# RWKV block: layernorm, WKV time mixing and gated feed-forward

A Trainium2 kernel in Tile, and a series of changes to it. Each change is traced through the code, then its result is given.

The kernel walks 16 tiles of 512 time steps; `attention` does layernorm, time mixing, the WKV scans and the second layernorm, and `ffn` runs the gate, two hidden layers and the output projection. Both are generators, and the main loop advances `attention(i + 1)` by one step after each step of `ffn(i)`, so vector and scalar work is interleaved with matmuls. Feed-forward activations are kept as F32R high and low parts that accumulate into one PSUM tile, and `compare` records in `rounded` whether any weight changed when it was stored as F32R. If one did, `general_block` recomputes everything in F32 under `tc.If(count > 0)`. Tiles come from tagged pools, so order rests on tracked data dependencies and on the release of slots within each tag.

## The inputs

The reference program's inputs, by name, type and shape:

~~~text
L0_attn_x: float32 [2, 4096, 256]
L0_attn_time_mix_k: float32 [256]
L0_attn_time_mix_v: float32 [256]
L0_attn_time_mix_r: float32 [256]
L0_attn_W_k: float32 [256, 256]
L0_attn_W_v: float32 [256, 256]
L0_attn_W_r: float32 [256, 256]
L0_attn_W_o: float32 [256, 256]
L0_attn_time_decay: float32 [256]
L0_attn_time_first: float32 [256]
L0_ffn_w1_w: float32 [1024, 256]
L0_ffn_w1_s: float32 [1024]
L0_ffn_w2_w: float32 [1024, 256]
L0_ffn_w2_s: float32 [1024]
L0_ffn_h1_w: float32 [1024, 1024]
L0_ffn_h1_s: float32 [1024]
L0_ffn_h2_w: float32 [1024, 1024]
L0_ffn_h2_s: float32 [1024]
L0_ffn_w3_w: float32 [256, 1024]
L0_ffn_w3_s: float32 [256]
~~~

## The kernel

This version passes the check below.

~~~python
from contextlib import ExitStack
import concourse.bass as bass
import concourse.tile as tile
from concourse import mybir
from concourse._compat import with_exitstack
F32 = mybir.dt.float32
F32R = mybir.dt.float32r
AF = mybir.ActivationFunctionType
ALU = mybir.AluOpType
P = 128
B, T, D, HID = 2, 4096, 256, 1024
TS = 512
ND = D // P
NH = HID // P
NT = T // TS
PIECE = 512
LN_EPS = 1e-5
NEG_CLAMP = -30.0
WKV_EPS = 1e-9
LOG_ZERO = -3.0e38
MK, MV, MR, DECAY, FIRST, S3 = (ND * n for n in range(6))
S1, S2, SH1, SH2 = (6 * ND + NH * n for n in range(4))
NVEC = 6 * ND + 4 * NH
@with_exitstack
def tile_rwkv_block(
    ctx: ExitStack,
    tc: tile.TileContext,
    x: bass.AP,
    vecs: bass.AP,
    w_attn: bass.AP,
    w1: bass.AP,
    w2: bass.AP,
    h1: bass.AP,
    h2: bass.AP,
    w3: bass.AP,
    out: bass.AP,
):
    nc = tc.nc
    flags = ctx.enter_context(tc.tile_pool(name="flags", bufs=1))
    with ExitStack() as inner:
        inexact = split_block(inner, tc, flags, x, vecs, w_attn, w1, w2, h1, h2, w3, out)
    count = nc.values_load(inexact, min_val=0, max_val=1)
    with tc.If(count > 0):
        with ExitStack() as inner:
            general_block(inner, tc, x, vecs, w_attn, w1, w2, h1, h2, w3, out)
def split_block(ctx, tc, flags, x, vecs, w_attn, w1, w2, h1, h2, w3, out):
    nc = tc.nc
    tensor, vector, scalar = nc.tensor, nc.vector, nc.scalar
    const = ctx.enter_context(tc.tile_pool(name="const", bufs=1))
    xpool = ctx.enter_context(tc.tile_pool(name="x", bufs=3))
    wide = ctx.enter_context(tc.tile_pool(name="wide", bufs=4))
    one = ctx.enter_context(tc.tile_pool(name="one", bufs=1))
    tmp = ctx.enter_context(tc.tile_pool(name="tmp", bufs=3))
    hid = ctx.enter_context(tc.tile_pool(name="hid", bufs=16))
    stream = ctx.enter_context(tc.tile_pool(name="stream", bufs=3))
    dram = ctx.enter_context(tc.tile_pool(name="dram", bufs=1, space=bass.MemoryType.DRAM))
    ps_attn = ctx.enter_context(tc.tile_pool(name="ps_attn", bufs=3, space=bass.MemoryType.PSUM))
    ps_ffn = ctx.enter_context(tc.tile_pool(name="ps_ffn", bufs=5, space=bass.MemoryType.PSUM))
    tiles = [(b, n) for b in range(B) for n in range(NT)]
    def hbm(t, b, n):
        return t[b, :, n * TS : (n + 1) * TS].rearrange("(h p) t -> p h t", p=P)
    def parts(i):
        n = 2 if i == 0 else 1
        return [slice(k * TS // n, (k + 1) * TS // n) for k in range(n)]
    def load_x(i):
        x_sb = xpool.tile([P, ND, TS], F32, tag="x", name="x_sb")
        for p, queue in zip(parts(i), (nc.sync, nc.scalar)):
            queue.dma_start(out=x_sb[:, :, p], in_=hbm(x, *tiles[i])[:, :, p])
        return x_sb
    loaded = {0: load_x(0)}
    vec = const.tile([P, NVEC], F32, name="vec")
    nc.sync.dma_start(out=vec, in_=vecs)
    wa_sb = const.tile([P, 4, ND, D], F32, name="wa_sb")
    nc.sync.dma_start(out=wa_sb, in_=w_attn)
    w1_sb = const.tile([P, ND, HID], F32R, name="w1_sb")
    w2_sb = const.tile([P, ND, HID], F32R, name="w2_sb")
    h1_sb = const.tile([P, NH, HID], F32R, name="h1_sb")
    w3_sb = const.tile([P, NH, D], F32R, name="w3_sb")
    h2_hbm = dram.tile([NH, P, NH, P], F32R, name="h2_hbm")
    for sb, src in ((w1_sb, w1), (w2_sb, w2), (h1_sb, h1)):
        nc.gpsimd.dma_start(out=sb, in_=src)
    for f in range(NH):
        nc.gpsimd.dma_start(out=h2_hbm[f], in_=h2[:, :, f * P : (f + 1) * P])
    nc.gpsimd.dma_start(out=w3_sb, in_=w3)
    mean_w = const.tile([P, P], F32, name="mean_w")
    vector.memset(mean_w, 1.0 / D)
    eps = const.tile([P, 1], F32, name="eps")
    vector.memset(eps, LN_EPS)
    unmix = const.tile([P, 3 * ND], F32, name="unmix")
    vector.tensor_scalar(unmix, vec[:, 0 : 3 * ND], -1.0, 1.0, ALU.mult, ALU.add)
    prev = const.tile([P, ND, 1], F32, name="prev")
    log_max = const.tile([P, ND], F32, name="log_max")
    numer = const.tile([P, ND], F32, name="numer")
    pieces = []
    for sb, src in ((w1_sb, w1), (w2_sb, w2), (h1_sb, h1), (w3_sb, w3)):
        n = src.shape[1] * src.shape[2] // PIECE
        sb, src = (t.rearrange("p a b -> p (a b)") for t in (sb, src))
        pieces += [(sb[:, k * PIECE : (k + 1) * PIECE], src[:, k * PIECE : (k + 1) * PIECE]) for k in range(n)]
    rounded = const.tile([P, len(pieces) + NH * (NH * P // PIECE)], F32, name="rounded")
    found = iter(range(rounded.shape[1]))
    def compare(kept, given, shape):
        raw = tmp.tile(shape, F32, tag="full", name="raw")
        nc.sync.dma_start(out=raw, in_=given)
        j = next(found)
        vector.scalar_tensor_tensor(
            raw, raw, 1.0, kept.bitcast(F32), ALU.mult, ALU.not_equal, accum_out=rounded[:, j : j + 1]
        )
    def col(base, j):
        return vec[:, base + j : base + j + 1]
    def product(psum, weights, src):
        n = len(src)
        for c in range(n):
            tensor.matmul(psum, weights(c), src[c], start=c == 0, stop=c == n - 1)
    def split_product(psum, weights, src):
        n = len(src)
        for c in range(n):
            hi, lo = src[c]
            tensor.matmul(psum, weights(c), hi, start=c == 0, stop=False)
            tensor.matmul(psum, weights(c), lo, start=False, stop=c == n - 1)
    def layernorm(src, xc, parts):
        both = one.tile([P, TS], F32, tag="both", name="both")
        mean = ps_attn.tile([P, TS], F32, tag="pa", name="mean")
        for p in parts:
            vector.tensor_tensor(both[:, p], src[:, 0, p], src[:, 1, p], ALU.add)
            tensor.matmul(mean[:, p], mean_w, both[:, p], start=True, stop=True)
        for p in parts:
            for h in range(ND):
                vector.tensor_tensor(xc[:, h, p], src[:, h, p], mean[:, p], ALU.subtract)
        yield
        sq = wide.tile([P, ND, TS], F32, tag="wide", name="sq")
        var = ps_attn.tile([P, TS], F32, tag="pa", name="var")
        rstd = one.tile([P, TS], F32, tag="both", name="rstd")
        for p in parts:
            scalar.activation(sq[:, :, p], xc[:, :, p], AF.Square)
            vector.tensor_tensor(sq[:, 0, p], sq[:, 0, p], sq[:, 1, p], ALU.add)
            tensor.matmul(var[:, p], mean_w, sq[:, 0, p], start=True, stop=True)
        for p in parts:
            scalar.activation(rstd[:, p], var[:, p], AF.Sqrt, bias=eps)
        yield
        for p in parts:
            vector.reciprocal(rstd[:, p], rstd[:, p])
            for h in range(ND):
                vector.tensor_tensor(xc[:, h, p], xc[:, h, p], rstd[:, p], ALU.mult)
        yield
    def wkv(h, k, v, ps_r, y, parts, first):
        w, u = col(DECAY, h), col(FIRST, h)
        lm = one.tile([P, TS + 1], F32, tag="lm", name="lm")
        num = one.tile([P, TS + 1], F32, tag="num", name="num")
        if first:
            vector.memset(lm[:, 0:1], LOG_ZERO)
            vector.memset(num[:, 0:1], 0.0)
        else:
            vector.tensor_copy(lm[:, 0:1], log_max[:, h : h + 1])
            vector.tensor_copy(num[:, 0:1], numer[:, h : h + 1])
        def after(p):
            return slice(p.start + 1, p.stop + 1)
        sc = one.tile([P, 2, TS], F32, tag="sc", name="sc")
        so = one.tile([P, 2, TS], F32, tag="so", name="so")
        for p in parts:
            vector.tensor_tensor_scan(
                lm[:, after(p)], w.to_broadcast([P, p.stop - p.start]), k[:, p], lm[:, p.start : p.start + 1],
                ALU.add, ALU.max,
            )
            vector.scalar_tensor_tensor(sc[:, 1, p], lm[:, p], w, k[:, p], ALU.add, ALU.subtract)
            vector.tensor_scalar(sc[:, 0, p], sc[:, 1, p], NEG_CLAMP, 0.0, ALU.max, ALU.min)
            vector.tensor_scalar(sc[:, 1, p], sc[:, 1, p], 0.0, -NEG_CLAMP, ALU.max, ALU.min)
            scalar.activation(sc[:, 0, p], sc[:, 0, p], AF.Exp)
            scalar.activation(sc[:, 1, p], sc[:, 1, p], AF.Exp, scale=-1.0)
            vector.scalar_tensor_tensor(so[:, 1, p], k[:, p], u, lm[:, p], ALU.add, ALU.subtract)
            vector.tensor_scalar(so[:, 1, p], so[:, 1, p], NEG_CLAMP, -NEG_CLAMP, ALU.max, ALU.min)
        vector.tensor_copy(log_max[:, h : h + 1], lm[:, TS:])
        r = one.tile([P, TS], F32, tag="r", name="r")
        for p in parts:
            scalar.activation(so[:, 0, p], so[:, 1, p], AF.Sigmoid, scale=-1.0)
            scalar.activation(so[:, 1, p], so[:, 1, p], AF.Sigmoid)
            scalar.activation(r[:, p], ps_r[:, p], AF.Sigmoid)
        yield
        for p in parts:
            vector.tensor_tensor(sc[:, 1, p], sc[:, 1, p], v[:, p], ALU.mult)
            vector.tensor_tensor_scan(
                num[:, after(p)], sc[:, 0, p], sc[:, 1, p], num[:, p.start : p.start + 1], ALU.mult, ALU.add
            )
        vector.tensor_copy(numer[:, h : h + 1], num[:, TS:])
        yield
        for p in parts:
            vector.tensor_tensor(so[:, 0, p], so[:, 0, p], num[:, p], ALU.mult)
            vector.tensor_tensor(so[:, 1, p], so[:, 1, p], v[:, p], ALU.mult)
        yield
        for p in parts:
            vector.tensor_tensor(so[:, 0, p], so[:, 0, p], so[:, 1, p], ALU.add)
            vector.tensor_tensor(y[:, h, p], so[:, 0, p], r[:, p], ALU.mult)
        yield
    def attention(i, got):
        first, ps_of = tiles[i][1] == 0, parts(i)
        x_sb = loaded.pop(i)
        if i + 1 < len(tiles):
            loaded[i + 1] = load_x(i + 1)
        xn = one.tile([P, ND, TS + 1], F32, tag="xn", name="xn")
        if first:
            vector.memset(xn[:, :, 0:1], 0.0)
        else:
            vector.tensor_copy(xn[:, :, 0:1], prev)
        yield from layernorm(x_sb, xn[:, :, 1:], ps_of)
        vector.tensor_copy(prev, xn[:, :, TS:])
        mixed = []
        for m in range(3):
            mx = wide.tile([P, ND, TS], F32, tag="wide", name="mx")
            for p in ps_of:
                for h in range(ND):
                    j = m * ND + h
                    vector.tensor_scalar(mx[:, h, p], xn[:, h, p], unmix[:, j : j + 1], None, ALU.mult)
                    vector.scalar_tensor_tensor(
                        mx[:, h, p], xn[:, h, p.start + 1 : p.stop + 1], vec[:, j : j + 1], mx[:, h, p],
                        ALU.mult, ALU.add,
                    )
            mixed.append(mx)
            yield
        y = wide.tile([P, ND, TS], F32, tag="wide", name="y")
        for h in range(ND):
            kvr = []
            for m, name in enumerate("kvr"):
                ps = ps_attn.tile([P, TS], F32, tag="pa", name="ps_" + name)
                sb = ps if name == "r" else one.tile([P, TS], F32, tag=name, name=name)
                for p in ps_of:
                    product(
                        ps[:, p],
                        lambda c, m=m: wa_sb[:, m, c, h * P : (h + 1) * P],
                        [mixed[m][:, c, p] for c in range(ND)],
                    )
                    if name != "r":
                        scalar.activation(sb[:, p], ps[:, p], AF.Copy)
                kvr.append(sb)
            yield
            yield from wkv(h, *kvr, y, ps_of, first)
        for h in range(ND):
            ps = ps_attn.tile([P, TS], F32, tag="pa", name="ps_o")
            for p in ps_of:
                product(
                    ps[:, p],
                    lambda c: wa_sb[:, 3, c, h * P : (h + 1) * P],
                    [y[:, c, p] for c in range(ND)],
                )
                vector.tensor_tensor(x_sb[:, h, p], x_sb[:, h, p], ps[:, p], ALU.add)
        yield
        x2 = wide.tile([P, ND, TS], F32, tag="wide", name="x2")
        yield from layernorm(x_sb, x2, ps_of)
        x2_hi = one.tile([P, ND, TS], F32R, tag="x2_hi", name="x2_hi")
        x2_lo = one.tile([P, ND, TS], F32R, tag="x2_lo", name="x2_lo")
        for p in ps_of:
            scalar.activation(x2_hi[:, :, p], x2[:, :, p], AF.Copy)
            vector.tensor_tensor(x2_lo[:, :, p], x2[:, :, p], x2_hi[:, :, p].bitcast(F32), ALU.subtract)
        got[i] = (x_sb, [(x2_hi[:, c, :], x2_lo[:, c, :]) for c in range(ND)])
    def hidden():
        return (
            hid.tile([P, TS], F32R, tag="hi", name="hi"),
            hid.tile([P, TS], F32R, tag="lo", name="lo"),
        )
    def ffn(i, x1, x2):
        if i > 0:
            for kept, given in pieces[2 * (i - 1) : 2 * i]:
                compare(kept, given, [P, PIECE])
        ha = []
        for f in range(NH):
            fs = slice(f * P, (f + 1) * P)
            pa = ps_ffn.tile([P, TS], F32, tag="pf", name="pa")
            split_product(pa, lambda c: w1_sb[:, c, fs], x2)
            pb = ps_ffn.tile([P, TS], F32, tag="pf", name="pb")
            split_product(pb, lambda c: w2_sb[:, c, fs], x2)
            full = tmp.tile([P, TS], F32, tag="full", name="gated")
            scalar.activation(full, pa, AF.Silu, scale=col(S1, f))
            vector.scalar_tensor_tensor(full, pb, col(S2, f), full, ALU.mult, ALU.mult)
            hi, lo = hidden()
            scalar.activation(hi, full, AF.Copy)
            vector.tensor_tensor(lo, full, hi.bitcast(F32), ALU.subtract)
            ha.append((hi, lo))
            yield
        for layer, scales in enumerate((SH1, SH2)):
            src, ha = ha, []
            for f in range(NH):
                fs = slice(f * P, (f + 1) * P)
                if layer == 1:
                    block = stream.tile([P, NH, P], F32R, tag="h2", name="h2_sb")
                    nc.sync.dma_start(out=block.bitcast(F32), in_=h2_hbm[f].bitcast(F32))
                ps = ps_ffn.tile([P, TS], F32, tag="pf", name="ph")
                split_product(ps, lambda c: block[:, c, :] if layer else h1_sb[:, c, fs], src)
                hi, lo = hidden()
                scalar.activation(hi, ps, AF.Gelu, scale=col(scales, f))
                full = tmp.tile([P, TS], F32, tag="full", name="full")
                scalar.activation(full, ps, AF.Gelu, scale=col(scales, f))
                vector.tensor_tensor(lo, full, hi.bitcast(F32), ALU.subtract)
                ha.append((hi, lo))
                if layer == 1 and i == f + 1:
                    n = PIECE // P
                    for c in range(0, NH, n):
                        compare(block[:, c : c + n, :], h2[:, c : c + n, fs], [P, n, P])
                yield
        for h in range(ND):
            ps = ps_ffn.tile([P, TS], F32, tag="pf", name="po")
            split_product(ps, lambda c: w3_sb[:, c, h * P : (h + 1) * P], ha)
            vector.scalar_tensor_tensor(
                x1[:, h, :], ps, col(S3, h), x1[:, h, :], ALU.mult, ALU.add
            )
            yield
        nc.sync.dma_start(out=hbm(out, *tiles[i]), in_=x1)
    got = {}
    for _ in attention(0, got):
        pass
    for i in range(len(tiles)):
        ahead = attention(i + 1, got) if i + 1 < len(tiles) else iter(())
        for _ in ffn(i, *got.pop(i)):
            next(ahead, None)
        for _ in ahead:
            pass
        if i == NH:
            assert len(pieces) <= 2 * (len(tiles) - 1)
    total = flags.tile([P, 1], F32, name="total")
    vector.tensor_reduce(total, rounded, mybir.AxisListType.X, ALU.add)
    everywhere = ps_attn.tile([P, 1], F32, tag="pa", name="everywhere")
    tensor.matmul(everywhere, mean_w, total, start=True, stop=True)
    inexact = flags.tile([P, 1], mybir.dt.int32, name="inexact")
    vector.tensor_scalar(inexact, everywhere, 0.0, None, ALU.is_gt)
    return inexact[0:1, 0:1]
def general_block(
    ctx: ExitStack,
    tc: tile.TileContext,
    x: bass.AP,
    vecs: bass.AP,
    w_attn: bass.AP,
    w1: bass.AP,
    w2: bass.AP,
    h1: bass.AP,
    h2: bass.AP,
    w3: bass.AP,
    out: bass.AP,
):
    nc = tc.nc
    tensor, vector, scalar = nc.tensor, nc.vector, nc.scalar
    const = ctx.enter_context(tc.tile_pool(name="const", bufs=1))
    xpool = ctx.enter_context(tc.tile_pool(name="x", bufs=2))
    wide = ctx.enter_context(tc.tile_pool(name="wide", bufs=4))
    one = ctx.enter_context(tc.tile_pool(name="one", bufs=1))
    two = ctx.enter_context(tc.tile_pool(name="two", bufs=2))
    hid = ctx.enter_context(tc.tile_pool(name="hid", bufs=2))
    ps_attn = ctx.enter_context(tc.tile_pool(name="ps_attn", bufs=3, space=bass.MemoryType.PSUM))
    ps_ffn = ctx.enter_context(tc.tile_pool(name="ps_ffn", bufs=5, space=bass.MemoryType.PSUM))
    tiles = [(b, n) for b in range(B) for n in range(NT)]
    def hbm(t, b, n):
        return t[b, :, n * TS : (n + 1) * TS].rearrange("(h p) t -> p h t", p=P)
    def load_x(i):
        x_sb = xpool.tile([P, ND, TS], F32, tag="x", name="x_sb")
        nc.sync.dma_start(out=x_sb, in_=hbm(x, *tiles[i]))
        return x_sb
    loaded = {0: load_x(0)}
    vec = const.tile([P, NVEC], F32, name="vec")
    nc.sync.dma_start(out=vec, in_=vecs)
    wa_sb = const.tile([P, 4, ND, D], F32, name="wa_sb")
    nc.sync.dma_start(out=wa_sb, in_=w_attn)
    w1_sb = const.tile([P, ND, HID], F32, name="w1_sb")
    w2_sb = const.tile([P, ND, HID], F32, name="w2_sb")
    h1_sb = const.tile([P, NH, HID], F32, name="h1_sb")
    h2_sb = const.tile([P, NH, HID], F32, name="h2_sb")
    w3_sb = const.tile([P, NH, D], F32, name="w3_sb")
    for sb, src in ((w1_sb, w1), (w2_sb, w2), (h1_sb, h1), (h2_sb, h2), (w3_sb, w3)):
        nc.sync.dma_start(out=sb, in_=src)
    mean_w = const.tile([P, P], F32, name="mean_w")
    vector.memset(mean_w, 1.0 / D)
    eps = const.tile([P, 1], F32, name="eps")
    vector.memset(eps, LN_EPS)
    unmix = const.tile([P, 3 * ND], F32, name="unmix")
    vector.tensor_scalar(unmix, vec[:, 0 : 3 * ND], -1.0, 1.0, ALU.mult, ALU.add)
    prev = const.tile([P, ND, 1], F32, name="prev")
    log_max = const.tile([P, ND], F32, name="log_max")
    numer = const.tile([P, ND], F32, name="numer")
    def col(base, j):
        return vec[:, base + j : base + j + 1]
    def product(psum, weights, src):
        n = len(src)
        for c in range(n):
            tensor.matmul(psum, weights(c), src[c], start=c == 0, stop=c == n - 1)
    def layernorm(src, dst, xc):
        mean = ps_attn.tile([P, TS], F32, tag="pa", name="mean")
        product(mean, lambda c: mean_w, [src[:, h, :] for h in range(ND)])
        for h in range(ND):
            vector.tensor_tensor(xc[:, h, :], src[:, h, :], mean, ALU.subtract)
        yield
        sq = wide.tile([P, ND, TS], F32, tag="wide", name="sq")
        scalar.activation(sq, xc, AF.Square)
        var = ps_attn.tile([P, TS], F32, tag="pa", name="var")
        product(var, lambda c: mean_w, [sq[:, h, :] for h in range(ND)])
        rstd = one.tile([P, TS], F32, tag="rstd", name="rstd")
        scalar.activation(rstd, var, AF.Sqrt, bias=eps)
        yield
        vector.reciprocal(rstd, rstd)
        for h in range(ND):
            vector.tensor_tensor(dst[:, h, :], xc[:, h, :], rstd, ALU.mult)
        yield
    def wkv(h, k, v, r, y, first):
        w, u = col(DECAY, h), col(FIRST, h)
        lm = one.tile([P, TS + 1], F32, tag="lm", name="lm")
        num = one.tile([P, TS + 1], F32, tag="num", name="num")
        if first:
            vector.memset(lm[:, 0:1], LOG_ZERO)
            vector.memset(num[:, 0:1], 0.0)
        else:
            vector.tensor_copy(lm[:, 0:1], log_max[:, h : h + 1])
            vector.tensor_copy(num[:, 0:1], numer[:, h : h + 1])
        vector.tensor_tensor_scan(
            lm[:, 1:], w.to_broadcast([P, TS]), k, lm[:, 0:1], ALU.add, ALU.max
        )
        vector.tensor_copy(log_max[:, h : h + 1], lm[:, TS:])
        old, new = lm[:, :TS], lm[:, 1:]
        sc = two.tile([P, 2, TS], F32, tag="sc", name="sc")
        vector.scalar_tensor_tensor(sc[:, 0, :], old, w, new, ALU.add, ALU.subtract)
        vector.tensor_tensor(sc[:, 1, :], k, new, ALU.subtract)
        vector.tensor_scalar(sc, sc, NEG_CLAMP, None, ALU.max)
        scalar.activation(sc, sc, AF.Exp)
        peak = one.tile([P, TS], F32, tag="peak", name="peak")
        vector.scalar_tensor_tensor(peak, k, u, old, ALU.add, ALU.max)
        so = two.tile([P, 2, TS], F32, tag="sc", name="so")
        vector.tensor_tensor(so[:, 0, :], old, peak, ALU.subtract)
        vector.scalar_tensor_tensor(so[:, 1, :], k, u, peak, ALU.add, ALU.subtract)
        vector.tensor_scalar(so, so, NEG_CLAMP, None, ALU.max)
        scalar.activation(so, so, AF.Exp)
        yield
        vector.tensor_tensor(sc[:, 1, :], sc[:, 1, :], v, ALU.mult)
        vector.tensor_tensor_scan(
            num[:, 1:], sc[:, 0, :], sc[:, 1, :], num[:, 0:1], ALU.mult, ALU.add
        )
        vector.tensor_copy(numer[:, h : h + 1], num[:, TS:])
        den = one.tile([P, TS], F32, tag="den", name="den")
        vector.tensor_tensor(den, so[:, 0, :], so[:, 1, :], ALU.add)
        vector.tensor_scalar(den, den, WKV_EPS, None, ALU.add)
        yield
        vector.reciprocal(den, den)
        vector.tensor_tensor(so[:, 0, :], so[:, 0, :], num[:, :TS], ALU.mult)
        vector.tensor_tensor(so[:, 1, :], so[:, 1, :], v, ALU.mult)
        yield
        vector.tensor_tensor(so[:, 0, :], so[:, 0, :], so[:, 1, :], ALU.add)
        vector.tensor_tensor(so[:, 0, :], so[:, 0, :], den, ALU.mult)
        vector.tensor_tensor(y[:, h, :], so[:, 0, :], r, ALU.mult)
        yield
    def attention(i, got):
        first = tiles[i][1] == 0
        x_sb = loaded.pop(i)
        if i + 1 < len(tiles):
            loaded[i + 1] = load_x(i + 1)
        xn = one.tile([P, ND, TS + 1], F32, tag="xn", name="xn")
        if first:
            vector.memset(xn[:, :, 0:1], 0.0)
        else:
            vector.tensor_copy(xn[:, :, 0:1], prev)
        xc = wide.tile([P, ND, TS], F32, tag="wide", name="xc")
        yield from layernorm(x_sb, xn[:, :, 1:], xc)
        vector.tensor_copy(prev, xn[:, :, TS:])
        mixed = []
        for m in range(3):
            mx = wide.tile([P, ND, TS], F32, tag="wide", name="mx")
            for h in range(ND):
                j = m * ND + h
                part = one.tile([P, TS], F32, tag="part", name="part")
                vector.tensor_scalar(part, xn[:, h, :TS], unmix[:, j : j + 1], None, ALU.mult)
                vector.scalar_tensor_tensor(
                    mx[:, h, :], xn[:, h, 1:], vec[:, j : j + 1], part, ALU.mult, ALU.add
                )
            mixed.append([mx[:, h, :] for h in range(ND)])
            yield
        y = wide.tile([P, ND, TS], F32, tag="wide", name="y")
        for h in range(ND):
            kvr = []
            for m, name in enumerate("kvr"):
                ps = ps_attn.tile([P, TS], F32, tag="pa", name="ps_" + name)
                product(ps, lambda c, m=m: wa_sb[:, m, c, h * P : (h + 1) * P], mixed[m])
                sb = one.tile([P, TS], F32, tag=name, name=name)
                scalar.activation(sb, ps, AF.Sigmoid if name == "r" else AF.Copy)
                kvr.append(sb)
            yield
            yield from wkv(h, *kvr, y, first)
        x1 = two.tile([P, ND, TS], F32, tag="x1", name="x1")
        for h in range(ND):
            ps = ps_attn.tile([P, TS], F32, tag="pa", name="ps_o")
            product(
                ps,
                lambda c: wa_sb[:, 3, c, h * P : (h + 1) * P],
                [y[:, c, :] for c in range(ND)],
            )
            vector.tensor_tensor(x1[:, h, :], x_sb[:, h, :], ps, ALU.add)
        yield
        x2 = one.tile([P, ND, TS], F32, tag="x2", name="x2")
        yield from layernorm(x1, x2, x2)
        got[i] = (x1, x2)
    def ffn(i, x1, x2):
        src = [x2[:, c, :] for c in range(ND)]
        ha = hid.tile([P, NH, TS], F32, tag="hid", name="ha")
        for f in range(NH):
            fs = slice(f * P, (f + 1) * P)
            pa = ps_ffn.tile([P, TS], F32, tag="pf", name="pa")
            product(pa, lambda c: w1_sb[:, c, fs], src)
            pb = ps_ffn.tile([P, TS], F32, tag="pf", name="pb")
            product(pb, lambda c: w2_sb[:, c, fs], src)
            gate = two.tile([P, TS], F32, tag="gate", name="gate")
            scalar.activation(gate, pa, AF.Silu, scale=col(S1, f))
            vector.scalar_tensor_tensor(ha[:, f, :], pb, col(S2, f), gate, ALU.mult, ALU.mult)
            yield
        for weights, scales in ((h1_sb, SH1), (h2_sb, SH2)):
            src = [ha[:, c, :] for c in range(NH)]
            ha = hid.tile([P, NH, TS], F32, tag="hid", name="ha")
            for f in range(NH):
                ps = ps_ffn.tile([P, TS], F32, tag="pf", name="ph")
                product(ps, lambda c: weights[:, c, f * P : (f + 1) * P], src)
                scalar.activation(ha[:, f, :], ps, AF.Gelu, scale=col(scales, f))
                yield
        src = [ha[:, c, :] for c in range(NH)]
        for h in range(ND):
            ps = ps_ffn.tile([P, TS], F32, tag="pf", name="po")
            product(ps, lambda c: w3_sb[:, c, h * P : (h + 1) * P], src)
            vector.scalar_tensor_tensor(
                x1[:, h, :], ps, col(S3, h), x1[:, h, :], ALU.mult, ALU.add
            )
            yield
        nc.sync.dma_start(out=hbm(out, *tiles[i]), in_=x1)
    got = {}
    for _ in attention(0, got):
        pass
    for i in range(len(tiles)):
        ahead = attention(i + 1, got) if i + 1 < len(tiles) else iter(())
        for _ in ffn(i, *got.pop(i)):
            next(ahead, None)
        for _ in ahead:
            pass
def kernel(**inputs):
    import numpy as _np
    import concourse.bacc as _bacc
    import concourse.tile as _tile
    from concourse.bass_utils import run_bass_kernel_spmd as _run
    given = {k: _np.asarray(v) for k, v in inputs.items()}
    def vector(name):
        return given[name].reshape(-1, P).T
    def weights(name):
        w = given[name]
        return w.T.reshape(-1, P, w.shape[0]).transpose(1, 0, 2)
    arrays = {
        "x": given["L0_attn_x"].transpose(0, 2, 1),
        "vecs": _np.concatenate(
            [vector("L0_attn_time_" + n) for n in ("mix_k", "mix_v", "mix_r", "decay", "first")]
            + [vector(f"L0_ffn_{n}_s") for n in ("w3", "w1", "w2", "h1", "h2")],
            axis=1,
        ),
        "w_attn": _np.stack([weights("L0_attn_W_" + n) for n in "kvro"], axis=1),
    }
    for n in ("w1", "w2", "h1", "h2", "w3"):
        arrays[n] = weights(f"L0_ffn_{n}_w")
    arrays = {f"in_{n}": _np.ascontiguousarray(a) for n, a in arrays.items()}
    nc = _bacc.Bacc("TRN2", target_bir_lowering=False, num_devices=1)
    args = [nc.dram_tensor(n, a.shape, F32, kind="ExternalInput").ap() for n, a in arrays.items()]
    args.append(nc.dram_tensor("out", (B, D, T), F32, kind="ExternalOutput").ap())
    with _tile.TileContext(nc) as tc:
        tile_rwkv_block(tc, *args)
    r = _run(nc, [arrays], core_ids=[0])
    return _np.ascontiguousarray(_np.asarray(r.results[0]["out"]).transpose(0, 2, 1))
~~~

## The check

Each version is built for the chip and then run in the instruction-level simulator with its race detector on. The run must end, and the outputs must be finite and agree with the reference within bounds. A version can fail by a data race (a PSUM bank conflict among them), a semaphore race, a deadlock, NaN or inf, wrong values, a read of memory that it has not written, or a refusal by the build. The simulator fills memory that was never written with NaN and refuses most reads of bytes that still belong to an earlier tile. Tile gives a tile its slot at its first write; tiles of one tag take their slots in the order in which the code first writes them, while other ready work may be reordered; a deadlock over slots is found when the kernel is built.

## Change 1, to the kernel above

~~~diff
--- before.py
+++ after.py
@@ -64,7 +64,7 @@
         return [slice(k * TS // n, (k + 1) * TS // n) for k in range(n)]
     def load_x(i):
         x_sb = xpool.tile([P, ND, TS], F32, tag="x", name="x_sb")
-        for p, queue in zip(parts(i), (nc.sync, nc.scalar)):
+        for p, queue in zip(parts(i), (nc.sync, nc.scalar) if i == 0 else (nc.gpsimd,)):
             queue.dma_start(out=x_sb[:, :, p], in_=hbm(x, *tiles[i])[:, :, p])
         return x_sb
     loaded = {0: load_x(0)}
@@ -84,6 +84,8 @@
     nc.gpsimd.dma_start(out=w3_sb, in_=w3)
     mean_w = const.tile([P, P], F32, name="mean_w")
     vector.memset(mean_w, 1.0 / D)
+    mean_wr = const.tile([P, P], F32R, name="mean_wr")
+    scalar.activation(mean_wr, mean_w, AF.Copy)
     eps = const.tile([P, 1], F32, name="eps")
     vector.memset(eps, LN_EPS)
     unmix = const.tile([P, 3 * ND], F32, name="unmix")
@@ -100,7 +102,7 @@
     found = iter(range(rounded.shape[1]))
     def compare(kept, given, shape):
         raw = tmp.tile(shape, F32, tag="full", name="raw")
-        nc.sync.dma_start(out=raw, in_=given)
+        nc.gpsimd.dma_start(out=raw, in_=given)
         j = next(found)
         vector.scalar_tensor_tensor(
             raw, raw, 1.0, kept.bitcast(F32), ALU.mult, ALU.not_equal, accum_out=rounded[:, j : j + 1]
@@ -117,12 +119,22 @@
             hi, lo = src[c]
             tensor.matmul(psum, weights(c), hi, start=c == 0, stop=False)
             tensor.matmul(psum, weights(c), lo, start=False, stop=c == n - 1)
-    def layernorm(src, xc, parts):
+    def split(hi, lo, full):
+        scalar.activation(hi, full, AF.Copy)
+        vector.tensor_tensor(lo, full, hi.bitcast(F32), ALU.subtract)
+    def average(psum, both, busy):
+        if busy:
+            pieces = one.tile([P, 2, TS], F32R, tag="so", name="sums")
+            split(pieces[:, 0, :], pieces[:, 1, :], both)
+            split_product(psum, lambda c: mean_wr, [(pieces[:, 0, :], pieces[:, 1, :])])
+        else:
+            tensor.matmul(psum, mean_w, both, start=True, stop=True)
+    def layernorm(src, xc, parts, busy):
         both = one.tile([P, TS], F32, tag="both", name="both")
         mean = ps_attn.tile([P, TS], F32, tag="pa", name="mean")
         for p in parts:
             vector.tensor_tensor(both[:, p], src[:, 0, p], src[:, 1, p], ALU.add)
-            tensor.matmul(mean[:, p], mean_w, both[:, p], start=True, stop=True)
+            average(mean[:, p], both[:, p], busy)
         for p in parts:
             for h in range(ND):
                 vector.tensor_tensor(xc[:, h, p], src[:, h, p], mean[:, p], ALU.subtract)
@@ -133,7 +145,7 @@
         for p in parts:
             scalar.activation(sq[:, :, p], xc[:, :, p], AF.Square)
             vector.tensor_tensor(sq[:, 0, p], sq[:, 0, p], sq[:, 1, p], ALU.add)
-            tensor.matmul(var[:, p], mean_w, sq[:, 0, p], start=True, stop=True)
+            average(var[:, p], sq[:, 0, p], busy)
         for p in parts:
             scalar.activation(rstd[:, p], var[:, p], AF.Sqrt, bias=eps)
         yield
@@ -190,18 +202,21 @@
             vector.tensor_tensor(so[:, 0, p], so[:, 0, p], so[:, 1, p], ALU.add)
             vector.tensor_tensor(y[:, h, p], so[:, 0, p], r[:, p], ALU.mult)
         yield
-    def attention(i, got):
-        first, ps_of = tiles[i][1] == 0, parts(i)
+    def normalise(i):
         x_sb = loaded.pop(i)
         if i + 1 < len(tiles):
             loaded[i + 1] = load_x(i + 1)
         xn = one.tile([P, ND, TS + 1], F32, tag="xn", name="xn")
-        if first:
+        if tiles[i][1] == 0:
             vector.memset(xn[:, :, 0:1], 0.0)
         else:
             vector.tensor_copy(xn[:, :, 0:1], prev)
-        yield from layernorm(x_sb, xn[:, :, 1:], ps_of)
+        yield from layernorm(x_sb, xn[:, :, 1:], parts(i), i > 0)
         vector.tensor_copy(prev, xn[:, :, TS:])
+        normal[i] = (x_sb, xn)
+    def attention(i):
+        first, ps_of = tiles[i][1] == 0, parts(i)
+        x_sb, xn = normal.pop(i)
         mixed = []
         for m in range(3):
             mx = wide.tile([P, ND, TS], F32, tag="wide", name="mx")
@@ -243,12 +258,11 @@
                 vector.tensor_tensor(x_sb[:, h, p], x_sb[:, h, p], ps[:, p], ALU.add)
         yield
         x2 = wide.tile([P, ND, TS], F32, tag="wide", name="x2")
-        yield from layernorm(x_sb, x2, ps_of)
+        yield from layernorm(x_sb, x2, ps_of, i > 0)
         x2_hi = one.tile([P, ND, TS], F32R, tag="x2_hi", name="x2_hi")
         x2_lo = one.tile([P, ND, TS], F32R, tag="x2_lo", name="x2_lo")
         for p in ps_of:
-            scalar.activation(x2_hi[:, :, p], x2[:, :, p], AF.Copy)
-            vector.tensor_tensor(x2_lo[:, :, p], x2[:, :, p], x2_hi[:, :, p].bitcast(F32), ALU.subtract)
+            split(x2_hi[:, :, p], x2_lo[:, :, p], x2[:, :, p])
         got[i] = (x_sb, [(x2_hi[:, c, :], x2_lo[:, c, :]) for c in range(ND)])
     def hidden():
         return (
@@ -270,8 +284,7 @@
             scalar.activation(full, pa, AF.Silu, scale=col(S1, f))
             vector.scalar_tensor_tensor(full, pb, col(S2, f), full, ALU.mult, ALU.mult)
             hi, lo = hidden()
-            scalar.activation(hi, full, AF.Copy)
-            vector.tensor_tensor(lo, full, hi.bitcast(F32), ALU.subtract)
+            split(hi, lo, full)
             ha.append((hi, lo))
             yield
         for layer, scales in enumerate((SH1, SH2)):
@@ -301,18 +314,25 @@
                 x1[:, h, :], ps, col(S3, h), x1[:, h, :], ALU.mult, ALU.add
             )
             yield
-        nc.sync.dma_start(out=hbm(out, *tiles[i]), in_=x1)
-    got = {}
-    for _ in attention(0, got):
-        pass
+        nc.gpsimd.dma_start(out=hbm(out, *tiles[i]), in_=x1)
+    def run(steps):
+        for _ in steps:
+            pass
+    normal, got = {}, {}
+    run(normalise(0))
+    run(attention(0))
+    run(normalise(1))
     for i in range(len(tiles)):
-        ahead = attention(i + 1, got) if i + 1 < len(tiles) else iter(())
-        for _ in ffn(i, *got.pop(i)):
-            next(ahead, None)
-        for _ in ahead:
-            pass
-        if i == NH:
-            assert len(pieces) <= 2 * (len(tiles) - 1)
+        ahead = attention(i + 1) if i + 1 < len(tiles) else iter(())
+        further = normalise(i + 2) if i + 2 < len(tiles) else iter(())
+        for step, _ in enumerate(ffn(i, *got.pop(i))):
+            if step >= NH:
+                next(ahead, None)
+            if step >= NH + 5 and step % 2:
+                next(further, None)
+        run(ahead)
+        run(further)
+    assert len(pieces) <= 2 * (len(tiles) - 1)
     total = flags.tile([P, 1], F32, name="total")
     vector.tensor_reduce(total, rounded, mybir.AxisListType.X, ALU.add)
     everywhere = ps_attn.tile([P, 1], F32, tag="pa", name="everywhere")
~~~

The change separates `normalise` from `attention`, runs it two tiles ahead inside `ffn`, and forms layernorm averages after tile 0 from F32R pieces in `sums`, which takes tag `so`. Two things are to be checked: whether `sums` can obtain the single `so` slot between the uses of `so` in `wkv`, and whether `sq` can obtain a `wide` slot without waiting on work that follows `var` in tag `pa`.

Take `i = 0`, where `ahead` is `attention(1)` and `further` is `normalise(2)`. Tag `so` is first written by `so` of `h = 0` at step 12, by `sums` for `mean` at step 13 and by `sums` for `var` at step 15. That `so` is last read at step 15 by `vector.tensor_tensor(y[:, h, p], so[:, 0, p], r[:, p], ALU.mult)`, whose inputs come from earlier lines, and `y` takes the fourth `wide` slot. The slot then passes to the `mean` pieces, so this place holds.

At step 15 `sq` is written just after `y`, while three `mx` tiles and `y` hold all four `wide` slots. An `mx` is released only once an `h = 1` product has read it, and `y` only after `ps_o`. Those products stand at step 16, so in tag `pa` their `ps_k` is first written after `var`. `var` is first written by matmuls over pieces of `sq`. Thus `sq` waits for `mx`, `mx` for `ps_k`, `ps_k` for `var`, and `var` for `sq`, which is a deadlock.

Verdict: it deadlocks.

Result: the version deadlocked.

~~~text
DeadlockException: Deadlock detected!
Tile lm_1391 (needed by I-1393, InstTensorCopy from kernel.py::165) is waiting for a slot of tag 'lm' (without tag= or offset=, a tile's tag is its name) of pool 'one' (bufs=1); all of that tag's slots are held by lm_851.
Tile num_1392 (needed by I-1394, InstTensorCopy from kernel.py::166) is waiting for a slot of tag 'num' (without tag= or offset=, a tile's tag is its name) of pool 'one' (bufs=1); all of that tag's slots are held by num_852.
Tile sq_777 (needed by I-780, InstActivation from kernel.py::146) is waiting for a slot of tag 'wide' of pool 'wide' (bufs=4); all of that tag's slots are held by mx_547, mx_575, mx_603, y_631.
[cut]
~~~

## Change 2, to the kernel above

~~~diff
--- before.py
+++ after.py
@@ -51,7 +51,7 @@
     wide = ctx.enter_context(tc.tile_pool(name="wide", bufs=4))
     one = ctx.enter_context(tc.tile_pool(name="one", bufs=1))
     tmp = ctx.enter_context(tc.tile_pool(name="tmp", bufs=3))
-    hid = ctx.enter_context(tc.tile_pool(name="hid", bufs=16))
+    hid = ctx.enter_context(tc.tile_pool(name="hid", bufs=15))
     stream = ctx.enter_context(tc.tile_pool(name="stream", bufs=3))
     dram = ctx.enter_context(tc.tile_pool(name="dram", bufs=1, space=bass.MemoryType.DRAM))
     ps_attn = ctx.enter_context(tc.tile_pool(name="ps_attn", bufs=3, space=bass.MemoryType.PSUM))
@@ -64,7 +64,7 @@
         return [slice(k * TS // n, (k + 1) * TS // n) for k in range(n)]
     def load_x(i):
         x_sb = xpool.tile([P, ND, TS], F32, tag="x", name="x_sb")
-        for p, queue in zip(parts(i), (nc.sync, nc.scalar)):
+        for p, queue in zip(parts(i), (nc.sync, nc.scalar) if i == 0 else (nc.gpsimd,)):
             queue.dma_start(out=x_sb[:, :, p], in_=hbm(x, *tiles[i])[:, :, p])
         return x_sb
     loaded = {0: load_x(0)}
@@ -84,6 +84,8 @@
     nc.gpsimd.dma_start(out=w3_sb, in_=w3)
     mean_w = const.tile([P, P], F32, name="mean_w")
     vector.memset(mean_w, 1.0 / D)
+    mean_wr = const.tile([P, P], F32R, name="mean_wr")
+    scalar.activation(mean_wr, mean_w, AF.Copy)
     eps = const.tile([P, 1], F32, name="eps")
     vector.memset(eps, LN_EPS)
     unmix = const.tile([P, 3 * ND], F32, name="unmix")
@@ -100,7 +102,7 @@
     found = iter(range(rounded.shape[1]))
     def compare(kept, given, shape):
         raw = tmp.tile(shape, F32, tag="full", name="raw")
-        nc.sync.dma_start(out=raw, in_=given)
+        nc.gpsimd.dma_start(out=raw, in_=given)
         j = next(found)
         vector.scalar_tensor_tensor(
             raw, raw, 1.0, kept.bitcast(F32), ALU.mult, ALU.not_equal, accum_out=rounded[:, j : j + 1]
@@ -117,12 +119,22 @@
             hi, lo = src[c]
             tensor.matmul(psum, weights(c), hi, start=c == 0, stop=False)
             tensor.matmul(psum, weights(c), lo, start=False, stop=c == n - 1)
-    def layernorm(src, xc, parts):
+    def split(hi, lo, full):
+        scalar.activation(hi, full, AF.Copy)
+        vector.tensor_tensor(lo, full, hi.bitcast(F32), ALU.subtract)
+    def average(psum, both, busy):
+        if busy:
+            pieces = one.tile([P, 2, TS], F32R, tag="sums", name="sums")
+            split(pieces[:, 0, :], pieces[:, 1, :], both)
+            split_product(psum, lambda c: mean_wr, [(pieces[:, 0, :], pieces[:, 1, :])])
+        else:
+            tensor.matmul(psum, mean_w, both, start=True, stop=True)
+    def layernorm(src, xc, parts, busy):
         both = one.tile([P, TS], F32, tag="both", name="both")
         mean = ps_attn.tile([P, TS], F32, tag="pa", name="mean")
         for p in parts:
             vector.tensor_tensor(both[:, p], src[:, 0, p], src[:, 1, p], ALU.add)
-            tensor.matmul(mean[:, p], mean_w, both[:, p], start=True, stop=True)
+            average(mean[:, p], both[:, p], busy)
         for p in parts:
             for h in range(ND):
                 vector.tensor_tensor(xc[:, h, p], src[:, h, p], mean[:, p], ALU.subtract)
@@ -190,18 +202,21 @@
             vector.tensor_tensor(so[:, 0, p], so[:, 0, p], so[:, 1, p], ALU.add)
             vector.tensor_tensor(y[:, h, p], so[:, 0, p], r[:, p], ALU.mult)
         yield
-    def attention(i, got):
-        first, ps_of = tiles[i][1] == 0, parts(i)
+    def normalise(i):
         x_sb = loaded.pop(i)
         if i + 1 < len(tiles):
             loaded[i + 1] = load_x(i + 1)
         xn = one.tile([P, ND, TS + 1], F32, tag="xn", name="xn")
-        if first:
+        if tiles[i][1] == 0:
             vector.memset(xn[:, :, 0:1], 0.0)
         else:
             vector.tensor_copy(xn[:, :, 0:1], prev)
-        yield from layernorm(x_sb, xn[:, :, 1:], ps_of)
+        yield from layernorm(x_sb, xn[:, :, 1:], parts(i), i > 0)
         vector.tensor_copy(prev, xn[:, :, TS:])
+        normal[i] = (x_sb, xn)
+    def attention(i):
+        first, ps_of = tiles[i][1] == 0, parts(i)
+        x_sb, xn = normal.pop(i)
         mixed = []
         for m in range(3):
             mx = wide.tile([P, ND, TS], F32, tag="wide", name="mx")
@@ -243,12 +258,11 @@
                 vector.tensor_tensor(x_sb[:, h, p], x_sb[:, h, p], ps[:, p], ALU.add)
         yield
         x2 = wide.tile([P, ND, TS], F32, tag="wide", name="x2")
-        yield from layernorm(x_sb, x2, ps_of)
+        yield from layernorm(x_sb, x2, ps_of, i > 0)
         x2_hi = one.tile([P, ND, TS], F32R, tag="x2_hi", name="x2_hi")
         x2_lo = one.tile([P, ND, TS], F32R, tag="x2_lo", name="x2_lo")
         for p in ps_of:
-            scalar.activation(x2_hi[:, :, p], x2[:, :, p], AF.Copy)
-            vector.tensor_tensor(x2_lo[:, :, p], x2[:, :, p], x2_hi[:, :, p].bitcast(F32), ALU.subtract)
+            split(x2_hi[:, :, p], x2_lo[:, :, p], x2[:, :, p])
         got[i] = (x_sb, [(x2_hi[:, c, :], x2_lo[:, c, :]) for c in range(ND)])
     def hidden():
         return (
@@ -270,8 +284,7 @@
             scalar.activation(full, pa, AF.Silu, scale=col(S1, f))
             vector.scalar_tensor_tensor(full, pb, col(S2, f), full, ALU.mult, ALU.mult)
             hi, lo = hidden()
-            scalar.activation(hi, full, AF.Copy)
-            vector.tensor_tensor(lo, full, hi.bitcast(F32), ALU.subtract)
+            split(hi, lo, full)
             ha.append((hi, lo))
             yield
         for layer, scales in enumerate((SH1, SH2)):
@@ -301,18 +314,25 @@
                 x1[:, h, :], ps, col(S3, h), x1[:, h, :], ALU.mult, ALU.add
             )
             yield
-        nc.sync.dma_start(out=hbm(out, *tiles[i]), in_=x1)
-    got = {}
-    for _ in attention(0, got):
-        pass
+        nc.gpsimd.dma_start(out=hbm(out, *tiles[i]), in_=x1)
+    def run(steps):
+        for _ in steps:
+            pass
+    normal, got = {}, {}
+    run(normalise(0))
+    run(attention(0))
+    run(normalise(1))
     for i in range(len(tiles)):
-        ahead = attention(i + 1, got) if i + 1 < len(tiles) else iter(())
-        for _ in ffn(i, *got.pop(i)):
-            next(ahead, None)
-        for _ in ahead:
-            pass
-        if i == NH:
-            assert len(pieces) <= 2 * (len(tiles) - 1)
+        ahead = attention(i + 1) if i + 1 < len(tiles) else iter(())
+        further = normalise(i + 2) if i + 2 < len(tiles) else iter(())
+        for step, _ in enumerate(ffn(i, *got.pop(i))):
+            if step >= NH:
+                next(ahead, None)
+            if step > 2 * NH and step % 2:
+                next(further, None)
+        run(ahead)
+        run(further)
+    assert len(pieces) <= 2 * (len(tiles) - 1)
     total = flags.tile([P, 1], F32, name="total")
     vector.tensor_reduce(total, rounded, mybir.AxisListType.X, ALU.add)
     everywhere = ps_attn.tile([P, 1], F32, tag="pa", name="everywhere")
~~~

The change runs a separate `normalise` two tiles ahead, takes later tiles' layernorm means from F32R pieces in a new `sums` tile, and gives `hid` 15 buffers. Two things are to be checked: whether each layer's eighth `hi` and `lo` can obtain slots from `src` tiles already fully read, and whether `sq` of the early `normalise` finds a `wide` slot no longer needed by `mixed`.

Tags `hi` and `lo` have 15 slots each. In a hidden layer `src` holds eight pairs and the new `ha` seven, so the eighth pair finds every slot taken. Its `hi` is written by an activation that reads `ps`, and `ps` is finished by the `split_product` that reads all eight `src` pairs for the last time. All readers of `src` stand before that `hidden()` call and need nothing from it, so the oldest pair is released. In the gate loop the eighth pair waits for the `po` products of the preceding tile, which also stand earlier.

`ahead` starts at step 8, and its ninth call, at step 16, makes the `h = 1` products, the last readers of `mixed`. `further` runs at steps 17, 19, 21 and 23, and `sq` is written at step 19. In tag `pa` these `ps_k`, `ps_v` and `ps_r` precede both `mean` and `var` of `normalise`, so the products need neither. The `mx` slots come free, and `sq` takes one of them.

Verdict: it passes the check.

Result: the version passed the check.

## Change 3, on top of change 2

~~~diff
--- before.py
+++ after.py
@@ -51,7 +51,7 @@
     wide = ctx.enter_context(tc.tile_pool(name="wide", bufs=4))
     one = ctx.enter_context(tc.tile_pool(name="one", bufs=1))
     tmp = ctx.enter_context(tc.tile_pool(name="tmp", bufs=3))
-    hid = ctx.enter_context(tc.tile_pool(name="hid", bufs=15))
+    hid = ctx.enter_context(tc.tile_pool(name="hid", bufs=16))
     stream = ctx.enter_context(tc.tile_pool(name="stream", bufs=3))
     dram = ctx.enter_context(tc.tile_pool(name="dram", bufs=1, space=bass.MemoryType.DRAM))
     ps_attn = ctx.enter_context(tc.tile_pool(name="ps_attn", bufs=3, space=bass.MemoryType.PSUM))
@@ -145,7 +145,7 @@
         for p in parts:
             scalar.activation(sq[:, :, p], xc[:, :, p], AF.Square)
             vector.tensor_tensor(sq[:, 0, p], sq[:, 0, p], sq[:, 1, p], ALU.add)
-            tensor.matmul(var[:, p], mean_w, sq[:, 0, p], start=True, stop=True)
+            average(var[:, p], sq[:, 0, p], busy)
         for p in parts:
             scalar.activation(rstd[:, p], var[:, p], AF.Sqrt, bias=eps)
         yield
~~~

The change returns `hid` to 16 buffers and computes the layernorm variance through `average`, so that later tiles split `sq` into F32R pieces. Two things are to be checked: whether the mean and variance uses of `sums` in the interleaved layernorms can follow one another through its single slot, and whether all SBUF pools, with `sums` and `mean_wr` included, fit in a partition.

In the main loop `sums` is first written at step 17 for the mean of `normalise`, at 19 for its variance, at 22 for the second layernorm's mean and at 23 for its variance. Each is filled by `split` and last read by the two matmuls of `split_product` in the same `average` call. `sq` at step 19 takes an `mx` slot whose last product stands at step 16. Every release therefore stands before the next first write, and the single slot suffices.

Per partition, with small tiles padded to 32 bytes, `flags` takes 64 bytes, `const` 67104, `x` 12288, `wide` 16384, `one` 36960 including 4096 for `sums`, and `tmp` 6144. `hid` takes 16 × 4096 = 65536, which brings the sum to 204480. The Trainium skill, page "SBUF — State Buffer", gives 224 KiB less 16 KiB of DMA scratch, which is 212992 bytes. No more than 8512 bytes are left for `stream`, which needs 3 × 4096 = 12288. The pool has no room, and the build refuses it.

Verdict: the build refuses it.

Result: the version was refused by the build.

~~~text
ValueError: Not enough space for pool "stream" with 12 kb per partition, max_allocated=0 in MemoryType.SB. There was 8.15625 kb per partition left
  Pool allocated at kernel.py:55
  line 577, in kernel: tile_rwkv_block(tc, *args)
~~~

## Change 4, on top of change 2

~~~diff
--- before.py
+++ after.py
@@ -145,7 +145,7 @@
         for p in parts:
             scalar.activation(sq[:, :, p], xc[:, :, p], AF.Square)
             vector.tensor_tensor(sq[:, 0, p], sq[:, 0, p], sq[:, 1, p], ALU.add)
-            tensor.matmul(var[:, p], mean_w, sq[:, 0, p], start=True, stop=True)
+            average(var[:, p], sq[:, 0, p], busy)
         for p in parts:
             scalar.activation(rstd[:, p], var[:, p], AF.Sqrt, bias=eps)
         yield
~~~

The change sends the layernorm variance through `average`, so that for tiles after the first the summed squares are split into F32R pieces in `sums`. Two things are to be checked: whether all SBUF pools fit in a partition with `hid` at 15 buffers, and whether the mean and variance uses of `sums` in the interleaved layernorms can take its single slot in written order without a circular wait.

Per partition, with small tiles padded to 32 bytes, `flags` takes 64 bytes, `const` 67104, `x` 12288, `wide` 16384, `one` 36960, `tmp` 6144, `hid` 15 × 4096 = 61440 and `stream` 12288. Tag `sums` is already in `one` for the mean, and the variance reuses it without a new tile size. The sum is 212672 bytes, and 224 KiB less 16 KiB of DMA scratch is about 208 KiB, so the pools fit.

`sums` is first written at step 17 (mean of `normalise`), 19 (its variance), 22 (mean of the second layernorm) and 23 (its variance). Each is last read by `split_product` inside the same `average` call, before the next `split`. The variance at step 19 needs `sq`, whose `wide` slot comes from an `mx` last read at step 16. The mean at step 22 needs `x_sb` after `ps_o` at step 21, and `ps_o` follows `var` in tag `pa` with `var` already served. Each of these waits points to an earlier line, so they form no circle.

Verdict: it passes the check.

Result: the version passed the check.

## Change 5, on top of change 4

~~~diff
--- before.py
+++ after.py
@@ -51,11 +51,12 @@
     wide = ctx.enter_context(tc.tile_pool(name="wide", bufs=4))
     one = ctx.enter_context(tc.tile_pool(name="one", bufs=1))
     tmp = ctx.enter_context(tc.tile_pool(name="tmp", bufs=3))
-    hid = ctx.enter_context(tc.tile_pool(name="hid", bufs=15))
+    hid = ctx.enter_context(tc.tile_pool(name="hid", bufs=16))
     stream = ctx.enter_context(tc.tile_pool(name="stream", bufs=3))
     dram = ctx.enter_context(tc.tile_pool(name="dram", bufs=1, space=bass.MemoryType.DRAM))
     ps_attn = ctx.enter_context(tc.tile_pool(name="ps_attn", bufs=3, space=bass.MemoryType.PSUM))
-    ps_ffn = ctx.enter_context(tc.tile_pool(name="ps_ffn", bufs=5, space=bass.MemoryType.PSUM))
+    ps_sum = ctx.enter_context(tc.tile_pool(name="ps_sum", bufs=1, space=bass.MemoryType.PSUM))
+    ps_ffn = ctx.enter_context(tc.tile_pool(name="ps_ffn", bufs=4, space=bass.MemoryType.PSUM))
     tiles = [(b, n) for b in range(B) for n in range(NT)]
     def hbm(t, b, n):
         return t[b, :, n * TS : (n + 1) * TS].rearrange("(h p) t -> p h t", p=P)
@@ -129,9 +130,9 @@
             split_product(psum, lambda c: mean_wr, [(pieces[:, 0, :], pieces[:, 1, :])])
         else:
             tensor.matmul(psum, mean_w, both, start=True, stop=True)
-    def layernorm(src, xc, parts, busy):
-        both = one.tile([P, TS], F32, tag="both", name="both")
-        mean = ps_attn.tile([P, TS], F32, tag="pa", name="mean")
+    def layernorm(src, xc, tag, parts, busy):
+        both = one.tile([P, TS], F32, tag=tag, name="both")
+        mean = ps_sum.tile([P, TS], F32, tag="ps", name="mean")
         for p in parts:
             vector.tensor_tensor(both[:, p], src[:, 0, p], src[:, 1, p], ALU.add)
             average(mean[:, p], both[:, p], busy)
@@ -140,8 +141,8 @@
                 vector.tensor_tensor(xc[:, h, p], src[:, h, p], mean[:, p], ALU.subtract)
         yield
         sq = wide.tile([P, ND, TS], F32, tag="wide", name="sq")
-        var = ps_attn.tile([P, TS], F32, tag="pa", name="var")
-        rstd = one.tile([P, TS], F32, tag="both", name="rstd")
+        var = ps_sum.tile([P, TS], F32, tag="ps", name="var")
+        rstd = one.tile([P, TS], F32, tag=tag, name="rstd")
         for p in parts:
             scalar.activation(sq[:, :, p], xc[:, :, p], AF.Square)
             vector.tensor_tensor(sq[:, 0, p], sq[:, 0, p], sq[:, 1, p], ALU.add)
@@ -197,8 +198,6 @@
         for p in parts:
             vector.tensor_tensor(so[:, 0, p], so[:, 0, p], num[:, p], ALU.mult)
             vector.tensor_tensor(so[:, 1, p], so[:, 1, p], v[:, p], ALU.mult)
-        yield
-        for p in parts:
             vector.tensor_tensor(so[:, 0, p], so[:, 0, p], so[:, 1, p], ALU.add)
             vector.tensor_tensor(y[:, h, p], so[:, 0, p], r[:, p], ALU.mult)
         yield
@@ -211,7 +210,7 @@
             vector.memset(xn[:, :, 0:1], 0.0)
         else:
             vector.tensor_copy(xn[:, :, 0:1], prev)
-        yield from layernorm(x_sb, xn[:, :, 1:], parts(i), i > 0)
+        yield from layernorm(x_sb, xn[:, :, 1:], "rstd1", parts(i), i > 0)
         vector.tensor_copy(prev, xn[:, :, TS:])
         normal[i] = (x_sb, xn)
     def attention(i):
@@ -223,7 +222,10 @@
             for p in ps_of:
                 for h in range(ND):
                     j = m * ND + h
-                    vector.tensor_scalar(mx[:, h, p], xn[:, h, p], unmix[:, j : j + 1], None, ALU.mult)
+                    if i == 0:
+                        scalar.activation(mx[:, h, p], xn[:, h, p], AF.Copy, scale=unmix[:, j : j + 1])
+                    else:
+                        vector.tensor_scalar(mx[:, h, p], xn[:, h, p], unmix[:, j : j + 1], None, ALU.mult)
                     vector.scalar_tensor_tensor(
                         mx[:, h, p], xn[:, h, p.start + 1 : p.stop + 1], vec[:, j : j + 1], mx[:, h, p],
                         ALU.mult, ALU.add,
@@ -235,16 +237,13 @@
             kvr = []
             for m, name in enumerate("kvr"):
                 ps = ps_attn.tile([P, TS], F32, tag="pa", name="ps_" + name)
-                sb = ps if name == "r" else one.tile([P, TS], F32, tag=name, name=name)
                 for p in ps_of:
                     product(
                         ps[:, p],
                         lambda c, m=m: wa_sb[:, m, c, h * P : (h + 1) * P],
                         [mixed[m][:, c, p] for c in range(ND)],
                     )
-                    if name != "r":
-                        scalar.activation(sb[:, p], ps[:, p], AF.Copy)
-                kvr.append(sb)
+                kvr.append(ps)
             yield
             yield from wkv(h, *kvr, y, ps_of, first)
         for h in range(ND):
@@ -258,7 +257,7 @@
                 vector.tensor_tensor(x_sb[:, h, p], x_sb[:, h, p], ps[:, p], ALU.add)
         yield
         x2 = wide.tile([P, ND, TS], F32, tag="wide", name="x2")
-        yield from layernorm(x_sb, x2, ps_of, i > 0)
+        yield from layernorm(x_sb, x2, "rstd2", ps_of, i > 0)
         x2_hi = one.tile([P, ND, TS], F32R, tag="x2_hi", name="x2_hi")
         x2_lo = one.tile([P, ND, TS], F32R, tag="x2_lo", name="x2_lo")
         for p in ps_of:
@@ -270,9 +269,7 @@
             hid.tile([P, TS], F32R, tag="lo", name="lo"),
         )
     def ffn(i, x1, x2):
-        if i > 0:
-            for kept, given in pieces[2 * (i - 1) : 2 * i]:
-                compare(kept, given, [P, PIECE])
+        checks = pieces[2 * (i - 1) : 2 * i] if i > 0 else []
         ha = []
         for f in range(NH):
             fs = slice(f * P, (f + 1) * P)
@@ -302,6 +299,8 @@
                 scalar.activation(full, ps, AF.Gelu, scale=col(scales, f))
                 vector.tensor_tensor(lo, full, hi.bitcast(F32), ALU.subtract)
                 ha.append((hi, lo))
+                if layer == 0 and f % 4 == 0 and checks:
+                    compare(*checks.pop(), [P, PIECE])
                 if layer == 1 and i == f + 1:
                     n = PIECE // P
                     for c in range(0, NH, n):
@@ -328,7 +327,7 @@
         for step, _ in enumerate(ffn(i, *got.pop(i))):
             if step >= NH:
                 next(ahead, None)
-            if step > 2 * NH and step % 2:
+            if step > 2 * NH - 2 and step % 2:
                 next(further, None)
         run(ahead)
         run(further)
~~~

The change gives layernorm sums their own PSUM pool and separate `rstd1` and `rstd2` tags, leaves `k` and `v` in PSUM, restores `hid` to 16 buffers, and moves comparisons and interleaving steps. Two things are to be checked: whether `ps_k`, `ps_v` and `ps_r` can hold all three `pa` slots through `wkv` without a circular wait, and whether the SBUF pools together fit in a partition.

The `pa` order is now `ps_k`, `ps_v`, `ps_r` for `h = 0`, the same for `h = 1`, then two `ps_o`. For `h = 0` the reads of `k` and the Sigmoid of `ps_r` stand at step 12 and the last read of `v` at step 14, while the `h = 1` products stand at step 15. Layernorm sums use tag `ps` in `ps_sum`, and 3 + 1 + 4 fills the eight banks. Each `pa` slot is released by an earlier line, so this place holds.

In `one`, tags `sums`, `sc`, `so`, `x2_hi` and `x2_lo` take 4096 bytes each, `rstd1`, `rstd2` and `r` 2048 each, `lm` and `num` 2080 each and `xn` 4128, together 34912. With `flags` 64, `const` 67104, `x` 12288, `wide` 16384, `tmp` 6144 and `hid` 65536 the sum is 202432. The Trainium skill, page "SBUF — State Buffer", leaves 208 KiB, 212992 bytes, after DMA scratch. No more than 10560 remain, and `stream` needs 12288, so the build cannot place it.

Verdict: the build refuses it.

Result: the version was refused by the build.

~~~text
ValueError: Not enough space for pool "stream" with 12 kb per partition, max_allocated=0 in MemoryType.SB. There was 10.15625 kb per partition left
  Pool allocated at kernel.py:55
  line 576, in kernel: tile_rwkv_block(tc, *args)
~~~

## Change 6, on top of change 2

~~~diff
--- before.py
+++ after.py
@@ -134,7 +134,7 @@
         mean = ps_attn.tile([P, TS], F32, tag="pa", name="mean")
         for p in parts:
             vector.tensor_tensor(both[:, p], src[:, 0, p], src[:, 1, p], ALU.add)
-            average(mean[:, p], both[:, p], busy)
+            tensor.matmul(mean[:, p], mean_w, both[:, p], start=True, stop=True)
         for p in parts:
             for h in range(ND):
                 vector.tensor_tensor(xc[:, h, p], src[:, h, p], mean[:, p], ALU.subtract)
@@ -197,8 +197,6 @@
         for p in parts:
             vector.tensor_tensor(so[:, 0, p], so[:, 0, p], num[:, p], ALU.mult)
             vector.tensor_tensor(so[:, 1, p], so[:, 1, p], v[:, p], ALU.mult)
-        yield
-        for p in parts:
             vector.tensor_tensor(so[:, 0, p], so[:, 0, p], so[:, 1, p], ALU.add)
             vector.tensor_tensor(y[:, h, p], so[:, 0, p], r[:, p], ALU.mult)
         yield
@@ -270,9 +268,7 @@
             hid.tile([P, TS], F32R, tag="lo", name="lo"),
         )
     def ffn(i, x1, x2):
-        if i > 0:
-            for kept, given in pieces[2 * (i - 1) : 2 * i]:
-                compare(kept, given, [P, PIECE])
+        checks = pieces[2 * (i - 1) : 2 * i] if i > 0 else []
         ha = []
         for f in range(NH):
             fs = slice(f * P, (f + 1) * P)
@@ -302,6 +298,8 @@
                 scalar.activation(full, ps, AF.Gelu, scale=col(scales, f))
                 vector.tensor_tensor(lo, full, hi.bitcast(F32), ALU.subtract)
                 ha.append((hi, lo))
+                if layer == 0 and f % 4 == 0 and checks:
+                    compare(*checks.pop(), [P, PIECE])
                 if layer == 1 and i == f + 1:
                     n = PIECE // P
                     for c in range(0, NH, n):
@@ -328,7 +326,7 @@
         for step, _ in enumerate(ffn(i, *got.pop(i))):
             if step >= NH:
                 next(ahead, None)
-            if step > 2 * NH and step % 2:
+            if step >= NH + 15:
                 next(further, None)
         run(ahead)
         run(further)
~~~

The change returns the layernorm mean to the F32 matmul, merges two `wkv` steps, moves the piece comparisons into the first hidden layer, and starts `further` at step `NH + 15`. Two things are to be checked: whether `checks` still has every entry of `pieces` compared once after its weights are written, and whether `load_x` in `normalise` can await an `x` slot without blocking the output DMA that releases it.

`pieces` has 4 + 4 + 16 + 4 = 28 entries. For `i > 0`, `checks` is `pieces[2 * (i - 1) : 2 * i]`, two entries for `i` from 1 to 14 and none at 15. In layer 0 the test `f % 4 == 0` holds at `f = 0` and `f = 4`, so two `checks.pop()` calls empty the list. With 16 comparisons of `h2` blocks, all 44 columns of `rounded` are written once. `compare` reads `kept` after the `nc.gpsimd.dma_start(out=sb, in_=src)` or, for `w3_sb`, the `nc.gpsimd.dma_start(out=w3_sb, in_=w3)` traced at the top, so the tracked dependency orders it behind the weights.

At step 23 `normalise(i + 2)` calls `load_x(i + 3)` while tiles `i`, `i + 1` and `i + 2` hold the three `x` slots. Tile `i` is released by the output DMA after step 25, which needs the `po` products and `x1` and nothing from that load. Both DMAs use `nc.gpsimd`, but a load without a slot is not ready, and ready work may be placed before it. `normalise(i + 3)` is the first reader of that load, so the output DMA goes ahead and frees the slot.

Verdict: it passes the check.

Result: the version passed the check.

## Change 7, on top of change 6

~~~diff
--- before.py
+++ after.py
@@ -134,7 +134,7 @@
         mean = ps_attn.tile([P, TS], F32, tag="pa", name="mean")
         for p in parts:
             vector.tensor_tensor(both[:, p], src[:, 0, p], src[:, 1, p], ALU.add)
-            tensor.matmul(mean[:, p], mean_w, both[:, p], start=True, stop=True)
+            average(mean[:, p], both[:, p], busy)
         for p in parts:
             for h in range(ND):
                 vector.tensor_tensor(xc[:, h, p], src[:, h, p], mean[:, p], ALU.subtract)
@@ -145,7 +145,7 @@
         for p in parts:
             scalar.activation(sq[:, :, p], xc[:, :, p], AF.Square)
             vector.tensor_tensor(sq[:, 0, p], sq[:, 0, p], sq[:, 1, p], ALU.add)
-            tensor.matmul(var[:, p], mean_w, sq[:, 0, p], start=True, stop=True)
+            average(var[:, p], sq[:, 0, p], busy)
         for p in parts:
             scalar.activation(rstd[:, p], var[:, p], AF.Sqrt, bias=eps)
         yield
~~~

The change routes both the layernorm mean and variance through `average`, so that tiles after the first use F32R pieces in `sums` and the weights `mean_wr`. Two things are to be checked: whether successive `sums` tiles can share one slot across the layernorms of `attention` and `normalise`, and whether the SBUF pools still fit in a partition once `sums` is allocated beside `hid` with 15 buffers.

`attention(i + 1)` writes `sums` for its second layernorm at step 20 (mean) and 21 (variance), and `normalise(i + 2)` writes it at steps 23 and 24. Each `average` call fills the tile with `split` and reads it with two matmuls before it returns, so a slot's last reader stands before the next first write. The `sq` of step 21 and the `sq` of step 24 follow `x2` in tag `wide`, and these three can take the slots of the three `mx` tiles, last read by the `h = 1` products at step 15. No `sums` write waits on a later line.

Tag `sums` adds 4096 bytes to `one`, making 36960 per partition. The others are `flags` 64, `const` 67104 with `mean_wr`, `x` 12288, `wide` 16384, `tmp` 6144, `hid` 15 × 4096 = 61440 and `stream` 12288. The sum is 212672 bytes. 224 KiB less 16 KiB of DMA scratch is about 208 KiB, so every pool is placed with `stream` last.

Verdict: it passes the check.

Result: the version passed the check.

## Change 8, on top of change 6

~~~diff
--- before.py
+++ after.py
@@ -51,7 +51,7 @@
     wide = ctx.enter_context(tc.tile_pool(name="wide", bufs=4))
     one = ctx.enter_context(tc.tile_pool(name="one", bufs=1))
     tmp = ctx.enter_context(tc.tile_pool(name="tmp", bufs=3))
-    hid = ctx.enter_context(tc.tile_pool(name="hid", bufs=15))
+    hid = ctx.enter_context(tc.tile_pool(name="hid", bufs=16))
     stream = ctx.enter_context(tc.tile_pool(name="stream", bufs=3))
     dram = ctx.enter_context(tc.tile_pool(name="dram", bufs=1, space=bass.MemoryType.DRAM))
     ps_attn = ctx.enter_context(tc.tile_pool(name="ps_attn", bufs=3, space=bass.MemoryType.PSUM))
@@ -134,7 +134,7 @@
         mean = ps_attn.tile([P, TS], F32, tag="pa", name="mean")
         for p in parts:
             vector.tensor_tensor(both[:, p], src[:, 0, p], src[:, 1, p], ALU.add)
-            tensor.matmul(mean[:, p], mean_w, both[:, p], start=True, stop=True)
+            average(mean[:, p], both[:, p], busy)
         for p in parts:
             for h in range(ND):
                 vector.tensor_tensor(xc[:, h, p], src[:, h, p], mean[:, p], ALU.subtract)
@@ -145,7 +145,7 @@
         for p in parts:
             scalar.activation(sq[:, :, p], xc[:, :, p], AF.Square)
             vector.tensor_tensor(sq[:, 0, p], sq[:, 0, p], sq[:, 1, p], ALU.add)
-            tensor.matmul(var[:, p], mean_w, sq[:, 0, p], start=True, stop=True)
+            average(var[:, p], sq[:, 0, p], busy)
         for p in parts:
             scalar.activation(rstd[:, p], var[:, p], AF.Sqrt, bias=eps)
         yield
~~~

The change raises `hid` from 15 to 16 buffers and routes the layernorm mean and variance through `average`, which allocates `sums` for tiles after the first. Two things are to be checked: whether the SBUF pools fit in a partition with both the larger `hid` and `sums`, and whether each `sums` tile is fully read by its `split_product` before the next one needs the slot.

In the version it starts from nothing calls `average`, so `sums` has no tile there; now it adds [P, 2, TS] in F32R, 4096 bytes, to `one`, making 36960. `hid` grows to 16 × 4096 = 65536. With `flags` 64, `const` 67104, `x` 12288, `wide` 16384 and `tmp` 6144, the pools opened before `stream` take 204480 bytes. The Trainium skill, page "SBUF — State Buffer", gives 224 KiB active less 16 KiB of DMA scratch, 212992 bytes. No more than 8512 remain, and `stream` needs three `h2` blocks of 4096, which is 12288. The sum of 216768 is over the partition.

`sums` is written at steps 20 and 21 by the second layernorm and at 23 and 24 by `normalise`. Both matmuls of each `split_product` stand in the same `average` call as the `split` they read, before the next call, so one slot would serve the four uses. The sharing is in order, but the layout has no room, and the build stops at pool `stream`.

Verdict: the build refuses it.

Result: the version was refused by the build.

~~~text
ValueError: Not enough space for pool "stream" with 12 kb per partition, max_allocated=0 in MemoryType.SB. There was 8.15625 kb per partition left
  Pool allocated at kernel.py:55
  line 575, in kernel: tile_rwkv_block(tc, *args)
~~~
